# A change to a kernel

A Trainium2 kernel in raw Bass. Each change is traced through the code before it is run; then its result is given, and at the end why.

## The inputs

From the reference program:

~~~python
kernel_name = 'mk_xattn_seq_d2_seqx_r8_7bf2e2'
~~~

The reference program's inputs, by name, type and shape:

~~~text
x: float32 [4, 512, 160]
ctx_768: float32 [4, 77, 96]
L0_xattn_Wq: float32 [160, 160]
L0_xattn_Wk: float32 [96, 160]
L0_xattn_Wv: float32 [96, 160]
L0_xattn_Wq_ca: float32 [4, 160]
L0_xattn_Wk_ca: float32 [96, 160]
L0_xattn_Wv_ca: float32 [96, 160]
L0_xattn_Wout: float32 [160, 160]
L0_xattn_b_out: float32 [160]
L1_xattn_g1: float32 [160]
L1_xattn_be1: float32 [160]
L1_xattn_wq1: float32 [160, 1280]
L1_xattn_wk1: float32 [160, 1280]
L1_xattn_wv1: float32 [160, 1280]
L1_xattn_wo1: float32 [1280, 160]
L1_xattn_bo1: float32 [160]
L1_xattn_g2: float32 [160]
L1_xattn_be2: float32 [160]
L1_xattn_wq2: float32 [160, 1280]
L1_xattn_wk2: float32 [96, 1280]
L1_xattn_wv2: float32 [96, 1280]
L1_xattn_wo2: float32 [1280, 160]
L1_xattn_bo2: float32 [160]
L1_xattn_g3: float32 [160]
L1_xattn_be3: float32 [160]
L1_xattn_w_ff1: float32 [160, 1280]
L1_xattn_b_ff1: float32 [1280]
L1_xattn_w_ff2: float32 [640, 160]
L1_xattn_b_ff2: float32 [160]
~~~

## The kernel

This version passes the check below. Parts that the changes do not touch are left out, as marked.

~~~python
from contextlib import ExitStack
import numpy as np
import concourse.bass as bass
from concourse import mybir
F32 = mybir.dt.float32
F32R = mybir.dt.float32r
ALU = mybir.AluOpType
ACT = mybir.ActivationFunctionType
AX_X = mybir.AxisListType.X
B, S, D = 4, 512, 160
P = 128
QT = S // P
DT = D - P
SK, CTX = 77, 96
NCA = 4
SE = SK - NCA
H0, HD0, HP = 8, 20, 32
G = H0 * HP // P
HG = H0 // G
# ... lines 20 to 29 left out
        self.sem = ctx.enter_context(nc.semaphore(name))
        self.per, self.credit, self.step = per, credit, step
    def at(self, b, k):
        return (b * self.per + (k + 1) + self.credit) * self.step
# ... lines 34 to 40 left out
        sb = lambda n, s, d=F32: ctx.enter_context(nc.sbuf_tensor(name + n, s, d))
# ... lines 42 to 48 left out
        self.half = sb("half", [P, QT])
        self.eps = sb("eps", [P, QT])
        self.rstd = sb("rstd", [P, QT])
        sig = lambda n, per, credit=0: Signal(ctx, nc, name + n, per, credit)
# ... lines 53 to 65 left out
        self.before, self.gain, self.shift = i * B, gain, shift
        self.x, self.hat, self.full, self.full_tail = store.x, store.hat, store.full, store.full_tail
        self.hi, self.lo, self.tail, self.stats = store.hi, store.lo, store.tail, store.stats
        self.moments, self.veps, self.half, self.eps = store.moments, store.veps, store.half, store.eps
# ... lines 70 to 150 left out
    def project(self, pe, bank, w, c0, n=P):
# ... lines 152 to 156 left out
    def project_tokens(self, pe, bank, w, c0, q, n=P):
# ... lines 158 to 165 left out
class Split:
    LOADS, ROUNDED, REST = 4, 2, 2
    def __init__(self, ctx, nc, name):
        sb = lambda n, s: ctx.enter_context(nc.sbuf_tensor(name + n, s, F32R))
# ... lines 170 to 184 left out
def selfattn(nc, block, x, ident, ln, next_ln, w_q, w_k, w_v, w_o, bias_o, banks):
    NU = NPAIR * QT
# ... lines 187 to 190 left out
    RING = 8
# ... lines 192 to 199 left out
    with ExitStack() as ctx:
        sb = lambda n, s, d=F32: ctx.enter_context(nc.sbuf_tensor("sa_" + n, s, d))
        sig = lambda n, per, credit=0, step=1: Signal(ctx, nc, "sa_" + n, per, credit, step)
# ... lines 203 to 205 left out
        probs = sb("probs", [P, 2, 2, QT, S])
        turned = sb("turned", [P, 2, 2, S])
# ... lines 208 to 211 left out
        b_scores, b_turn, b_out, b_proj = [banks.pair(0), banks.pair(2)], banks[4:6], banks[6], banks[7]
        s_q = sig("q_projected", NPAIR, 2)
        s_k = sig("k_projected", NPAIR, 2)
        s_v = sig("v_projected", NPAIR, 2)
# ... lines 216 to 229 left out
        s_pv = sig("pv_made", NU, 6 * QT)
        s_att = sig("att_copied", NPAIR, 1)
        s_o = sig("out_projected", 2, 2)
        s_bias = sig("bias_added", 1)
        s_x = sig("x_updated", 2, 2)
# ... lines 235 to 240 left out
        def _(pe):
# ... lines 242 to 247 left out
            def project_v(b, j, bank=b_proj):
                for t in range(2):
                    last = ln.project_tokens(pe, bank[:, t * 2 * P:(t + 1) * 2 * P], w_v, j // 2 * 2 * P, j % 2 * 2 + t, 2 * P)
                last.then_inc(s_v.sem, 1)
# ... lines 252 to 262 left out
            def scores(b, u):
# ... lines 264 to 269 left out
                for i, (a, c) in enumerate(((0, 0), (1, 0), (0, 1))):
                    for e in range(2):
                        rows = slice(e * HD, (e + 1) * HD)
# ... lines 273 to 275 left out
            def turns(b, u):
# ... lines 277 to 279 left out
                for e in range(2):
                    if u == 0:
                        pe.wait_ge(s_x.sem, s_x.at(b, e - 2))
# ... lines 283 to 286 left out
            def pv(b, u):
# ... lines 288 to 297 left out
                last.then_inc(s_pv.sem, 1)
# ... lines 299 to 319 left out
            def batch(b, more):
                for d in range(ND):
# ... lines 322 to 327 left out
                    if d == TURN_MAIN:
                        norm.turn_main(pe, nb, ident, b_proj, lambda: pe.wait_ge(s_klo.sem, s_klo.at(b, d // 2 + 2)))
                    if d == TURN_TAIL:
                        norm.turn_tail(pe, nb, ident, b_proj, lambda: pe.wait_ge(s_klo.sem, s_klo.at(b, d // 2 + 2)))
# ... lines 332 to 348 left out
                for q in range(1, QT):
                    last = project_out(q, 0, NPAIR)
                    if q % 2 == 1:
                        last.then_inc(s_o.sem, 1)
            over_batches(pe, batch)
        @block.scalar
        def _(act):
# ... lines 356 to 365 left out
            def round_k(b, j, bank=b_proj):
                act.wait_ge(s_k.sem, s_k.at(b, j))
                act.copy(k_parts[:, j % 2, 0, :], bank).then_inc(s_khi.sem, 1)
# ... lines 369 to 376 left out
            def copy_att(b, j):
                act.wait_ge(s_pv.sem, s_pv.at(b, QT * j + QT - 1))
                act.wait_ge(s_o.sem, s_o.at(b, -1))
                act.copy(att[:, j, :], b_out).then_inc(s_att.sem, 1)
            def copy_turned(b, u):
                act.wait_ge(s_turn.sem, s_turn.at(b, 2 * u + 1))
                act.wait_ge(s_pv.sem, s_pv.at(b, u - 2))
                act.copy(turned[:, u % 2, 1, :], b_turn[1]).then_inc(s_evac_act.sem, 1)
# ... lines 385 to 415 left out
        def _(dve):
# ... lines 417 to 422 left out
            def rest_q(b, j, bank=b_proj):
                dve.wait_ge(s_qhi.sem, s_qhi.at(b, j))
                dve.scalar_tensor_tensor(out=q_parts[:, j % 2, 1, :], in0=bank, scalar=SCALE1, in1=q_parts[:, j % 2, 0, :].bitcast(F32),
                                         op0=ALU.mult, op1=ALU.subtract).then_inc(s_qlo.sem, 1)
# ... lines 427 to 429 left out
            def copy_v(b, j, bank=b_proj):
                dve.wait_ge(s_v.sem, s_v.at(b, j))
                dve.wait_ge(s_pv.sem, s_pv.at(b, 2 * QT * (V_BEFORE[j // 2] + 1) - 1))
# ... lines 433 to 439 left out
            def copy_turned(b, u):
                dve.wait_ge(s_turn.sem, s_turn.at(b, 2 * u))
                dve.wait_ge(s_pv.sem, s_pv.at(b, u - 2))
                dve.tensor_copy(turned[:, u % 2, 0, :], b_turn[0]).then_inc(s_evac.sem, 1)
            def update(b):
                for half in range(2):
                    dve.wait_ge(s_o.sem, s_o.at(b, half))
# ... lines 447 to 449 left out
                    dve.tensor_tensor(xt, b_turn[half][:, 0:2 * D], xt, ALU.add).then_inc(s_x.sem, 1)
# ... lines 451 to 490 left out
        def _(pool):
            def scale(b, u):
# ... lines 493 to 495 left out
                for e in range(2):
                    pool.tensor_scalar(probs[:, j % 2, e, q, :], probs[:, j % 2, e, q, :], inverse[:, u % RING, e:e + 1], 1.0,
                                       ALU.mult, ALU.mult).then_inc(s_norm.sem, 1)
            def add_bias(b):
                pool.wait_ge(ln.s_hat.sem, ln.s_hat.at(ln.before + b, QT - 1))
                xt = x[:, bass.ds(b * QT, QT), :]
                pool.tensor_tensor(xt, xt, bias_o[:].unsqueeze(1).broadcast_to([P, QT, D]), ALU.add).then_inc(s_bias.sem, 1)
# ... lines 503 to 516 left out
        return lambda eng: eng.wait_ge(s_x.sem, s_x.at(B - 1, 1))
OUT_LAG = 7
class Turns:
    BANKS = (2, 3)
    def __init__(self, ctx, nc, units, delta):
        self.items = []
        for s in range(units + OUT_LAG):
            self.items += Turns.of_slot(s, units, delta)
        self.s_made = ctx.enter_context(nc.semaphore("ad_turn_bank_filled"))
        self.s_act = ctx.enter_context(nc.semaphore("ad_turn_bank_copied_act"))
        self.s_dve = ctx.enter_context(nc.semaphore("ad_turn_bank_copied_dve"))
    @staticmethod
    def of_slot(s, units, delta):
        b, k = divmod(s, QT)
# ... lines 531 to 551 stand in the diff
        n = self.items.index(item) - 2
        if n >= 0:
            self.wait_copied(pe, self.items[n])
    def wait_made(self, eng, item):
        eng.wait_ge(self.s_made, self.items.index(item) + 1)
    def copied(self, item):
        return self.s_dve if Turns.by_vector(item) else self.s_act
    def wait_copied(self, eng, item):
        same = [i for i in self.items if Turns.by_vector(i) == Turns.by_vector(item)]
        eng.wait_ge(self.copied(item), same.index(item) + 1)
def adapter(nc, t, x, ident, ctx_t, banks, splits, raws, later, last, next_ln):
    w = lambda n: t["L0_xattn_" + n]
    with ExitStack() as ctx:
        sb = lambda n, s, d=F32: ctx.enter_context(nc.sbuf_tensor("ad_" + n, s, d))
        sig = lambda n, per=1, credit=0, step=1: Signal(ctx, nc, "ad_" + n, per, credit, step)
        HC = H0 * HP
        NP = H0 // 2
# ... lines 569 to 575 stand in the diff
        wk, wv, wk_ca, wv_ca = (sb(n, [CTX, H0, HP]) for n in ("wk", "wv", "wk_ca", "wv_ca"))
        wq_ca = sb("wq_ca", [NCA, H0, HP])
        b_o = sb("b_out", [P, D])
        expand = sb("expand", [CTX, S])
        own = sb("own", [P, G, H0])
        context = sb("context", [SK, B, CTX])
        tokens = sb("tokens", [NCA, B, CTX])
        x_pad = sb("x_pad", [P, 3, QT, H0, HP])
        x_t = sb("x_t", [P, 2, G, S])
        q_t = sb("q_t", [P, 2, G, S])
        q1 = sb("q1", [P, G, B, CTX])
# ... lines 587 to 604 stand in the diff
        columns = lambda c: slice(c * (INNER // B), (c + 1) * (INNER // B))
        chunks = {3 + n: divmod(n, B) for n in range(B * len(splits))}
        flat = lambda tile: tile.rearrange("p a b -> p (a b)")
# ... lines 608 to 614 stand in the diff
            ("ident", "first_x", "other_x", "weights", "wq", "out_weights", "raw", "later", "last", "context"))
        s_zero = ctx.enter_context(nc.semaphore("ad_cleared"))
        s_zero_pad = ctx.enter_context(nc.semaphore("ad_pad_cleared"))
# ... lines 618 to 621 left out
        s_q1p = sig("token_queries_projected")
        s_q1 = sig("token_queries_copied")
# ... lines 624 to 631 stand in the diff
        s_k2 = sig("token_keys_spread", B)
        s_s1 = sig("scores1_made")
# ... lines 634 to 650 left out
        s_sub = sig("shifted")
        s_exp = sig("exp_made")
# ... lines 653 to 660 stand in the diff
        block = ctx.enter_context(nc.Block())
        @block.sync
        def _(sp):
            rows = t["ctx_768"]
            tiles = t["x"].rearrange("b (q p) d -> p (b q) d", p=P)
            by_head = lambda ap: ap.rearrange("r (h c) -> r h c", h=H0)
            to = lambda h: slice(HP * (h % HG), HP * (h % HG) + HD0)
            sp.dma_start(ident[:], t["ident"]).then_inc(s_ident, 16)
            sp.dma_start(context[:], rows.rearrange("b k c -> k b c")).then_inc(s_ctx, 16)
            sp.dma_start(tokens[:], rows[:, SE:SK, :].rearrange("b k c -> k b c")).then_inc(s_ctx, 16)
            sp.dma_start(x[:, 0:QT, :], tiles[:, 0:QT, :]).then_inc(s_in, 16)
            sp.dma_start(own[:], t["own"]).then_inc(s_w, 16)
            sp.wait_ge(s_zero, 5)
            for tile, name in ((wq_ca, "Wq_ca"), (wk, "Wk"), (wk_ca, "Wk_ca"), (wv_ca, "Wv_ca"), (wv, "Wv")):
                sp.dma_start(tile[:, :, 0:HD0], by_head(w(name))).then_inc(s_w, 16)
            sp.wait_ge(s_zero, 7)
            for h in range(H0):
                sp.dma_start(wq[to(h), h // HG, :, 0:HD0], by_head(w("Wq")[h * HD0:(h + 1) * HD0, :])).then_inc(s_wq, 16)
            sp.dma_start(x[:, QT:, :], tiles[:, QT:, :]).then_inc(s_xrest, 16)
            for h in range(H0):
                sp.dma_start(wo[to(h), h // HG, :], w("Wout")[h * HD0:(h + 1) * HD0, :]).then_inc(s_wo, 16)
            sp.dma_start(b_o[:], w("b_out").unsqueeze(0).broadcast_to([P, D])).then_inc(s_wo, 16)
            sp.dma_start(expand[:], t["expand"]).then_inc(s_wo, 16)
# ... lines 684 to 693 left out
        def _(pe):
            next_ln.start_tensor(pe)
            def turn_x(b, g):
# ... lines 697 to 702 left out
                last.then_inc(ring.s_made, 1)
            def project_queries(b, g):
                item = ("queries", b, g)
                pe.wait_ge(s_wq, 16 * H0)
# ... lines 707 to 712 left out
                last.then_inc(ring.s_made, 1)
            def scores1(s):
# ... lines 715 to 723 left out
                for e in range(2):
                    g, j = divmod(2 * p + e, HG)
                    rows = slice(j * HP, (j + 1) * HP)
                    last = pe.matmul(banks[e][0:CTX, :], q1[rows, g, b, :], x_t[rows, b % 2, g, :], start=True, stop=True)
                last.then_inc(s_s1.sem, 1)
            def turn_probs1(s, e):
# ... lines 730 to 732 left out
                for k in range(QT):
                    last = pe.transpose(ring.bank(banks, item)[:, k * CTX:(k + 1) * CTX],
                                        probs1[:, (2 * s + e) % 4, k * P:(k + 1) * P], ident[0:CTX, 0:CTX])
                last.then_inc(ring.s_made, 1)
# ... lines 737 to 743 stand in the diff
                    for j in range(HG):
                        last = pe.matmul(b_token[j * HP:(j + 1) * HP, g * CTX:(g + 1) * CTX], x_pad[:, b % 3, k, HG * g + j, :],
                                         turned1[:, j, k, :], start=(k == 0), stop=(k == QT - 1))
                last.then_inc(s_pv1.sem, 1)
            def project_hs1(b):
                pe.wait_ge(s_hs1.sem, s_hs1.at(b, 0))
                for g in range(G):
                    for k in range(G):
                        last = pe.matmul(b_token[:, g * CTX:(g + 1) * CTX], flat(wq[:, k, g * HG:(g + 1) * HG, :]), hs1[:, k, :],
                                         start=(k == 0), stop=(k == G - 1))
                last.then_inc(s_q2p.sem, 1)
            def scores2(b):
                pe.wait_ge(s_q2.sem, s_q2.at(b, 0))
                pe.wait_ge(s_k2.sem, s_k2.at(0, b))
                for g in range(G):
                    last = pe.matmul(b_token[0:CTX, g * HG * NCA:(g + 1) * HG * NCA], q2[:, g, :],
                                     k2_diag[:, b, g, :, :].rearrange("p h k -> p (h k)"), start=True, stop=True)
                last.then_inc(s_s2.sem, 1)
            def expand_probs2(b):
                item = ("expanded", b, 0)
# ... lines 764 to 778 stand in the diff
                    for g in range(G):
                        ring.wait_copied(pe, ("queries", b, g))
                    pe.wait_ge(s_kd.sem, s_kd.at(b, 0))
                if u > 0:
                    pe.wait_ge(s_sub.sem, s_sub.at(u - 1, 0))
                for g in range(G):
# ... lines 785 to 820 stand in the diff
                last = pe.transpose(b_token[0:CTX, b * SK:(b + 1) * SK], context[:, b, :], ident[0:SK, 0:SK])
            last.then_inc(s_cturn.sem, 1)
# ... lines 823 to 825 left out
            for g in range(G):
                last = pe.matmul(b_small[:, g, 0:B * CTX], flat(wq_ca[:, g * HG:(g + 1) * HG, :]), flat(tokens[:]), start=True, stop=True)
            last.then_inc(s_q1p.sem, 1)
            pe.wait_ge(s_ct.sem, s_ct.at(0, 0))
            for g in range(G):
                cols = slice(g * HG, (g + 1) * HG)
                own_tokens = ctx_t[:, :, SE:SK]
                pe.matmul(b_s1[:, g, 0:NK], flat(wk[:, cols, :]), ctx_t[:, :, 0:SE], start=True, stop=True)
                pe.matmul(b_s1[:, g, NK:NK + B * NCA], flat(wk_ca[:, cols, :]), own_tokens, start=True, stop=True)
                last = pe.matmul(b_s1[:, g, NK + B * NCA:NK + 2 * B * NCA], flat(wv_ca[:, cols, :]), own_tokens, start=True, stop=True)
            last.then_inc(s_kp.sem, 1)
# ... lines 837 to 847 stand in the diff
                if 1 <= s < NU:
                    scores1(s)
# ... lines 850 to 856 left out
                if 0 <= s - OUT_LAG < NU - 3:
                    project_out(s - OUT_LAG)
# ... lines 859 to 868 stand in the diff
                if k == 0 and 1 <= b <= B:
                    products1(b - 1, 1)
                if k == 1 and 1 <= b <= B:
                    scores2(b - 1)
                if k == 1 and b + 1 < B:
# ... lines 874 to 881 stand in the diff
                    pe.wait_ge(s_exp1.sem, s_exp1.at(NU - 1, 1))
                    next_ln.turn(pe, 0, ident, banks[0:2], lambda i: None)
# ... lines 884 to 886 left out
        def _(act):
            next_ln.start_scalar(act)
            def copy_turned1(s, e):
# ... lines 890 to 894 left out
                act.copy(turned1[:, (2 * p + e) % HG, :, :].rearrange("p k c -> p (k c)"), ring.bank(banks, item)[:, 0:QT * CTX]).then_inc(ring.s_act, 1)
# ... lines 896 to 902 left out
            def exp(u):
                p = probs[:, u % 2, :, :, :].rearrange("p g h k -> p (g h k)")
                act.wait_ge(s_sub.sem, s_sub.at(u, 0))
                act.activation(p, p, ACT.Exp).then_inc(s_exp.sem, 1)
# ... lines 907 to 920 stand in the diff
                if b >= 2:
                    act.wait_ge(s_s.sem, s_s.at((b - 2) * QT + QT - 1, 0))
                act.activation(q_t[:, b % 2, g, :], ring.bank(banks, item), ACT.Copy, scale=SCALE0).then_inc(ring.s_act, 1)
            def copy_x(b):
# ... lines 925 to 929 left out
                act.copy(x_t[:, b % 2, 0, :], ring.bank(banks, item)).then_inc(ring.s_act, 1)
            def copy_hs1(b):
# ... lines 932 to 934 left out
                act.copy(flat(hs1[:]), b_token[:, 0:G * CTX]).then_inc(s_hs1.sem, 1)
            def copy_q2(b):
# ... lines 937 to 939 left out
                act.activation(flat(q2[:]), b_token[:, 0:G * CTX], ACT.Copy, scale=SCALE0).then_inc(s_q2.sem, 1)
            def exp2(b):
                act.wait_ge(s_sub2.sem, s_sub2.at(b, 0))
# ... lines 943 to 951 stand in the diff
            act.wait_ge(s_q1p.sem, s_q1p.at(0, 0))
            act.activation(q1[:].rearrange("p g b c -> p g (b c)"), b_small[:, :, 0:B * CTX], ACT.Copy, scale=SCALE0).then_inc(s_q1.sem, 1)
            exp1(0, 0)
            exp1(0, 1)
            for g in range(G):
# ... lines 957 to 968 stand in the diff
                    copy_turned1(s - 1, 0)
# ... lines 970 to 987 left out
                if k == 1 and b + 1 < B:
# ... lines 989 to 998 stand in the diff
                    act.wait_ge(s_later, 16 * len(later))
                    next_ln.scale_and_round(act, 0, banks[0:2], lambda eng: None)
        @block.vector
# ... lines 1002 to 1008 stand in the diff
                    dve.wait_ge(s_pv1.sem, s_pv1.at(b - 3, 1))
                dve.tensor_copy(x_pad[:, b % 3, :, :, 0:HD0].rearrange("p q h c -> p (q h) c"),
                                x[:, b * QT:(b + 1) * QT, :].rearrange("p q (h c) -> p (q h) c", h=H0)).then_inc(s_pad.sem, 1)
            def copy_x(b):
# ... lines 1013 to 1017 left out
                dve.tensor_copy(x_t[:, b % 2, 1, :], ring.bank(banks, item)).then_inc(ring.s_dve, 1)
# ... lines 1019 to 1026 left out
            def shift(u):
                s4 = b_small[:, :, 0:HG * SE].rearrange("p g (h k) -> p g h k", h=HG)
                m = top[:, u % 2, :].rearrange("p (g h) -> p g h", g=G)
                dve.wait_ge(s_s.sem, s_s.at(u, 0))
# ... lines 1031 to 1049 stand in the diff
                    dve.wait_ge(s_bias.sem, s_bias.at(u // QT, 0))
                dve.tensor_tensor(x[:, u, :], out_of(u), x[:, u, :], ALU.add).then_inc(s_x.sem, 1)
            s3 = b_token[0:CTX, 0:HT].rearrange("p (h k) -> p h k", h=H0)
            spread = lambda tile: tile[:].unsqueeze(2).broadcast_to([CTX, H0, NCA])
            def shift2(b):
# ... lines 1055 to 1059 left out
                dve.tensor_tensor(probs2[:], s3, spread(top2), ALU.subtract).then_inc(s_sub2.sem, 1)
            def finish2(b):
                dve.wait_ge(s_exp2.sem, s_exp2.at(b, 0))
                dve.tensor_reduce(total2[:], probs2[:], AX_X, ALU.add).then_inc(s_sum2.sem, 1)
# ... lines 1064 to 1066 left out
                dve.tensor_tensor(probs2[:], probs2[:], spread(inverse2), ALU.mult).then_inc(s_norm2.sem, 1)
# ... lines 1068 to 1072 left out
            for g in range(G):
                each = b_s1[:, g, B * SK:B * SK + B * NCA].rearrange("p (b t) -> p b t", b=B)
                dve.tensor_tensor(v2_t[:, g, :, :, :], each.unsqueeze(2).broadcast_to([P, B, H0, NCA]),
                                  own[:, g, :].unsqueeze(1).unsqueeze(3).broadcast_to([P, B, H0, NCA]), ALU.mult).then_inc(s_v2t.sem, 1)
# ... lines 1077 to 1079 left out
            for s in range(SLOTS):
# ... lines 1081 to 1088 left out
                if 0 <= s - OUT_LAG < NU - 3:
                    update(s - OUT_LAG)
                if 0 <= u < NU:
                    shift(u)
# ... lines 1093 to 1103 stand in the diff
                    dve.wait_ge(s_x.sem, s_x.at(QT - 1, 0))
                    next_ln.statistics(dve, 0)
# ... lines 1106 to 1111 left out
        @block.gpsimd
        def _(pool):
# ... lines 1114 to 1119 stand in the diff
                if b >= 2:
# ... lines 1121 to 1126 stand in the diff
                pool.tensor_tensor(xb, xb, b_o[:].unsqueeze(1).broadcast_to([P, QT, D]), ALU.add).then_inc(s_bias.sem, 1)
            pool.wait_ge(s_w, 16 * N_W)
            pool.wait_ge(s_ka.sem, s_ka.at(0, 0))
            spread_keys(0)
            for b in range(B):
                c = B * SE + b * NCA
                pool.tensor_tensor(k2_diag[:, b, :, :, :], each(k_all[:, :, c:c + NCA]).broadcast_to([P, G, HG, NCA]),
                                   mask.unsqueeze(1).unsqueeze(3).broadcast_to([P, G, HG, NCA]), ALU.mult).then_inc(s_k2.sem, 1)
            for s in range(SLOTS):
                b, k = divmod(s, QT)
                u = s - DELTA
                if s < NU:
                    pool.wait_ge(s_inv1.sem, s_inv1.at(s, 0))
                    for e in range(2):
                        i = (2 * s + e) % 4
                        pool.tensor_scalar(probs1[:, i, :], probs1[:, i, :], inverse1[:, i:i + 1], 1.0, ALU.mult, ALU.mult).then_inc(s_norm1.sem, 1)
                if 0 <= u < NU:
                    pr = probs[:, u % 2, :, :, :].rearrange("p g h k -> p (g h) k")
                    pool.wait_ge(s_inv.sem, s_inv.at(u, 0))
                    pool.tensor_tensor(pr, pr, inverse[:, u % 2, :].unsqueeze(2).broadcast_to([P, H0, SE]), ALU.mult).then_inc(s_norm.sem, 1)
                if s in chunks:
                    i, c = chunks[s]
# ... lines 1149 to 1154 stand in the diff
                    pool.wait_ge(s_wo, 16 * N_WO)
                if k == 3 and b < B:
# ... lines 1157 to 1159 left out
class Folded:
    WIDTH = 119
    STARTS = tuple(range(0, H1 * SK, WIDTH))
    TILES = len(STARTS)
    CHUNKS = 4
    CH = H1 // CHUNKS
    EVEN = CH * SK + 1
    def __init__(self, ctx, nc):
        sb = lambda n, s, d: ctx.enter_context(nc.sbuf_tensor("fold_" + n, s, d))
# ... lines 1169 to 1171 left out
    def rows(self, i):
        return min(self.WIDTH, H1 * SK - self.STARTS[i])
    def pair(self, tile, j):
        at = lambda h: h // self.CH * self.EVEN + h % self.CH * SK
        first, step = at(2 * j), at(2 * j + 1) - at(2 * j)
        both = tile.rearrange("p b c k -> p b (c k)")[:, :, first:first + 2 * step]
# ... lines 1178 to 1185 left out
def crossattn(nc, block, x, x_ready, ident, ctx_t, ln, next_ln, wq_t, w_k, w_v, w_o, folded, bias_o, banks, next_w, next_parts, later):
# ... lines 1187 to 1190 left out
    HH = H1 // 2
    CH = folded.CH
    RING = 3
    GROUPS = [list(range(i, min(i + QT, folded.TILES))) for i in range(0, folded.TILES, QT)]
    NG = len(GROUPS)
# ... lines 1196 to 1198 left out
    with ExitStack() as ctx:
        sb = lambda n, s, d=F32: ctx.enter_context(nc.sbuf_tensor("ca_" + n, s, d))
        sig = lambda n, per, credit=0, step=1: Signal(ctx, nc, "ca_" + n, per, credit, step)
        k_t = sb("k_t", [P, BUFS, N])
        v_t = sb("v_t", [P, BUFS, N])
        probs = sb("probs", [P, RING, 2, HH, SK])
        turned = sb("turned", [folded.WIDTH, folded.TILES, P])
# ... lines 1206 to 1212 left out
        b_scores, b_turn, b_out = [banks.pair(0), banks.pair(2)], banks[4:6], banks[6:8]
        s_kp = sig("k_made", NPAIR)
        s_vp = sig("v_made", NPAIR)
        s_k = sig("k_copied", NPAIR, 1)
        s_v = sig("v_copied", NPAIR, 1)
# ... lines 1218 to 1238 left out
        s_pv = sig("products_made", NG, NG)
        s_bias = sig("bias_added", 1)
        s_x = sig("x_updated", 1, 2)
# ... lines 1242 to 1246 left out
        half = lambda e: slice(e * HD, (e + 1) * HD)
# ... lines 1248 to 1274 left out
        def _(sp):
            for j in range(NPAIR):
                sp.wait_ge(s_u0.sem, s_u0.at(0, j))
                sp.wait_ge(s_u1.sem, s_u1.at(0, j))
                for e in range(2):
                    for i, p, k, n in folded.pieces(2 * j + e):
                        sp.dma_start(folded.values[p:p + n, :, i, :], stage[j % BUFS][k:k + n, e, :, :]).then_inc(s_placed[j % BUFS], 16)
# ... lines 1282 to 1287 left out
        def _(pe):
# ... lines 1289 to 1293 left out
            def values(j):
                pe.wait_ge(s_v.sem, s_v.at(0, j - 1))
                pe.matmul(b_v[:, 0:N], w_v[:, cols(j)], all_keys, start=True, stop=True).then_inc(s_vp.sem, 1)
# ... lines 1297 to 1307 left out
            def outputs(j, part):
                if part == 0:
                    pe.wait_ge(s_v.sem, s_v.at(0, j))
# ... lines 1311 to 1346 left out
            def products(t, g):
                if t == 0 and g == 0:
                    for j in range(NPAIR - BUFS, NPAIR):
                        pe.wait_ge(s_placed[j % BUFS], placed(j))
                if g == 0:
                    pe.wait_ge(s_x.sem, s_x.at(t - 2, 0))
                pe.wait_ge(s_evac.sem, s_evac.at(t, g))
                for i in GROUPS[g]:
                    w = folded.rows(i)
                    last = pe.matmul(b_out[t % 2][:, 0:D], turned[0:w, i, :], folded.values[0:w, t // QT, i, :],
                                     start=(i == 0), stop=(i == folded.TILES - 1))
                last.then_inc(s_pv.sem, 1)
# ... lines 1359 to 1380 left out
            for t in range(NT):
# ... lines 1382 to 1385 left out
                if t % QT == TURN_AT:
                    norm, nb = following(t // QT)
                    norm.turn_main(pe, nb, ident, turn_bank(t, "main"), lambda: wait_turn_bank(pe, t, "main"))
                    norm.turn_tail(pe, nb, ident, turn_bank(t, "tail"), lambda: wait_turn_bank(pe, t, "tail"))
# ... lines 1390 to 1401 left out
        def copy_outputs(copy, eng, j, part, done):
# ... lines 1403 to 1405 left out
            copy(stage[j % BUFS][:, :, batches[part], :].rearrange("p e b d -> p e (b d)"), b_u[0:SK, :, 0:two * D]).then_inc(done.sem, 1)
        @block.scalar
        def _(act):
# ... lines 1409 to 1418 left out
            def copy_turned(t, g):
                act.wait_ge(s_turn.sem, s_turn.at(t, g))
                act.wait_ge(s_pv.sem, s_pv.at(t - 1, g))
                if t == 0 and g == 0:
                    act.wait_ge(s_placed[(NPAIR - BUFS) % BUFS], placed(NPAIR - BUFS))
                n = len(GROUPS[g])
                w = max(folded.rows(i) for i in GROUPS[g])
                to = turned[0:w, GROUPS[g][0]:GROUPS[g][0] + n, :].rearrange("p i q -> p (i q)")
                act.copy(to, turn_bank(t, g)[0:w, 0:n * P]).then_inc(s_evac.sem, 1)
            copy_keys(0)
            for j in range(NPAIR):
                act.wait_ge(s_main.sem, s_main.at(0, j))
                act.copy(by_head(folded.hi[:], j), by_batch(b_main)).then_inc(s_hi.sem, 1)
                act.wait_ge(s_tail.sem, s_tail.at(0, j))
                act.copy(by_head(folded.tail[:], j), by_batch(b_tail[0:3 * DT])).then_inc(s_hi.sem, 1)
# ... lines 1434 to 1464 left out
        def _(dve):
# ... lines 1466 to 1469 left out
            def copy_values(j):
                dve.wait_ge(s_vp.sem, s_vp.at(0, j))
                dve.wait_ge(s_u.sem, s_u.at(0, 2 * (j - 2) + 1))
                dve.tensor_copy(v_t[:, j % BUFS, :], b_v[:, 0:N]).then_inc(s_v.sem, 1)
            def shift(t, u):
# ... lines 1475 to 1483 left out
                dve.tensor_tensor(p, s4, m.unsqueeze(3).broadcast_to([P, 2, CH, SK]), ALU.subtract).then_inc(s_sub.sem, 1)
            def invert(t, u):
                dve.wait_ge(s_exp.sem, s_exp.at(t, u))
                dve.tensor_reduce(total[:, t % RING, u, :], probs[:, t % RING, u, :, :], AX_X, ALU.add).then_inc(s_sum.sem, 1)
                dve.wait_ge(s_sum.sem, s_sum.at(t, u))
                dve.reciprocal(inverse[:, t % RING, u, :], total[:, t % RING, u, :]).then_inc(s_inv.sem, 1)
            def update(t):
                dve.wait_ge(s_pv.sem, s_pv.at(t, NG - 1))
# ... lines 1492 to 1570 left out
        return Handover(parts=lambda eng: (eng.wait_ge(s_rounded.sem, s_rounded.at(B - 1, Split.ROUNDED - 1)),
                                           eng.wait_ge(s_rest.sem, s_rest.at(B - 1, Split.REST - 1))),
                        loaded=lambda eng: eng.wait_ge(s_later, 16 * len(later)),
                        updated=lambda eng: eng.wait_ge(s_x.sem, s_x.at(NT - 1, 0)))
def feedfwd(nc, block, cross, x, ident, ln, w_1, b_1, w_2, bias_o, banks, out):
    with ExitStack() as ctx:
        sb = lambda n, s, d=F32: ctx.enter_context(nc.sbuf_tensor("ff_" + n, s, d))
        sig = lambda n, per, credit=0, step=1: Signal(ctx, nc, "ff_" + n, per, credit, step)
        gate = sb("gate", [P, 2, S])
        h = sb("h", [P, NF, S])
        b_gate, b_a, b_out, b_ln = banks[0:2], banks[2:4], banks[4:6], banks[6:8]
# ... lines 1582 to 1585 left out
        s_o = sig("out_projected", 2, 1)
        s_bias = sig("bias_added", 1)
        s_x = sig("x_updated", QT, QT)
# ... lines 1589 to 1683 left out
        self.parts, self.loaded, self.updated = parts, loaded, updated
# ... lines 1685 to 1693 left out
def build(nc, t, out):
    w = lambda n: t["L1_xattn_" + n]
    with ExitStack() as ctx:
        psum = ctx.enter_context(nc.psum_tensor("banks", [P, 8, 512], F32))
        banks = Banks(psum)
        keep = lambda n, s, d=F32: ctx.enter_context(nc.sbuf_tensor(n, s, d))
        x = keep("x", [P, B * QT, D])
        ident = keep("ident", [P, P])
        ctx_t = keep("ctx_t", [CTX, B, SK])
# ... lines 1703 to 1726 left out
        with ExitStack() as folding:
            folded = Folded(folding, nc)
# ... lines 1729 to 1747 left out
~~~

## The check

Each version is built for the chip and then run in the instruction-level simulator with its race detector on. The run must end, and the outputs must be finite and agree with the reference within bounds. A version can fail by a data race, a semaphore race, a deadlock, NaN or inf, wrong values, a read of memory that it has not written, or a refusal by the build. The simulator fills memory that was never written with NaN and refuses most reads of bytes that still belong to an earlier tile.

## Change 1, to the kernel above

~~~diff
--- before.py
+++ after.py
@@ -531,21 +531,21 @@
         u = s - delta
         out = [("x", 0, g) for g in range(G)] + [("queries", 0, g) for g in range(G)] if s == 0 else []
         out += [("probs1", s - 1, e) for e in range(2)] if 1 <= s <= units else []
-        out += [("probs", u - 1, g) for g in range(G)] if 1 <= u <= units else []
+        out += [("probs", u - 1, 0)] if 1 <= u <= units else []
         if k == 0 and b + 1 < B:
             out += [("x", b + 1, g) for g in range(G)]
         if k == 1 and b + 1 < B:
             out += [("queries", b + 1, 0)]
         if k == 2 and 1 <= b <= B:
             out += [("expanded", b - 1, 0)]
-        if k == 2 and b == 0:
-            out += [("token_outputs", 0, 0)]
+        if k == 3 and b < B:
+            out += [("folded", b, i) for i in range(2)]
         if k == 3 and b + 1 < B:
             out += [("queries", b + 1, 1)]
         return out
     @staticmethod
     def by_vector(item):
-        return item[0] in ("x", "probs") and item[2] == 1
+        return item[0] == "folded" or item[0] == "x" and item[2] == 1
     def bank(self, banks, item):
         return banks[Turns.BANKS[self.items.index(item) % 2]]
     def wait_free(self, pe, item):
@@ -569,7 +569,10 @@
         NU = B * QT
         DELTA = 1
         SLOTS = NU + DELTA + 3
-        HR = 5
+        TR = 5
+        CH = -(-(H0 * SE) // P)
+        REST = H0 * SE - (CH - 1) * P
+        STEP = HG * SE + P
         HT = H0 * NCA
         wq = sb("wq", [P, G, H0, HP])
         wo = sb("wo", [P, G, D])
@@ -587,18 +590,18 @@
         k_all = sb("k_all", [P, G, B * SK])
         k_diag = sb("k_diag", [P, 2, G, HG, SE])
         k2_diag = sb("k2_diag", [P, B, G, HG, NCA])
-        v_all = sb("v_all", [SE, B, HC])
+        v_all = sb("v_all", [P, G, B * SE])
+        v_diag = sb("v_diag", [P, G * STEP])
+        folded = sb("folded", [P, 2, CH, D])
         v2_t = sb("v2_t", [P, G, B, H0, NCA])
-        v2_out = sb("v2_out", [P, D])
         probs = sb("probs", [P, 2, G, HG, SE])
-        turned = sb("turned", [SE, 2, G, HG * P])
+        turned = sb("turned", [P, TR, (CH - 1) * P])
+        turned_end = sb("turned_end", [P, 2, QT, P])
         probs1 = sb("probs1", [CTX, 4, S])
         turned1 = sb("turned1", [P, HG, QT, CTX])
         hs1 = sb("hs1", [P, G, CTX])
         q2 = sb("q2", [P, G, CTX])
         probs2 = sb("probs2", [CTX, H0, NCA])
-        probs2x = sb("probs2x", [P, S])
-        heads = sb("heads", [P, HR, G, P])
         negmax1, total1, inverse1 = (sb(n, [CTX, 4]) for n in ("negmax1", "total1", "inverse1"))
         top, total, inverse = (sb(n, [P, 2, H0]) for n in ("top", "total", "inverse"))
         top2, total2, inverse2 = (sb(n, [CTX, H0]) for n in ("top2", "total2", "inverse2"))
@@ -608,7 +611,7 @@
         ring = Turns(ctx, nc, NU, DELTA)
         NK = B * SE
         b_s1, b_small, b_token, b_out = banks.pair(0), banks.pair(5), banks[7], banks[4]
-        OUT = G * P
+        OUT = P
         out_banks = {NU - 3: banks[5], NU - 2: banks[6]}
         out_of = lambda u: out_banks.get(u, b_out)[:, OUT:OUT + D]
         s_ident, s_in, s_xrest, s_w, s_wq, s_wo, s_raw, s_later, s_last, s_ctx = (ctx.enter_context(nc.semaphore(f"ad_{n}_loaded")) for n in
@@ -624,8 +627,9 @@
         s_kp = sig("keys_projected")
         s_ka = sig("keys_copied")
         s_v2t = sig("token_values_spread", G)
-        s_vp = sig("values_projected", 2)
-        s_v = sig("values_copied", 2)
+        s_vp = sig("values_projected", G)
+        s_v = sig("values_copied", G)
+        s_vd = sig("values_spread")
         s_pad = sig("x_padded")
         s_bias = sig("bias_added")
         s_kd = sig("keys_spread")
@@ -653,8 +657,8 @@
         s_sum = sig("sum_made")
         s_inv = sig("inverse_made")
         s_norm = sig("probs_scaled")
-        s_pv = sig("products_made")
-        s_heads = sig("heads_copied")
+        s_end = sig("end_turned")
+        s_end_copied = sig("end_copied")
         s_o = sig("out_projected")
         s_x = sig("x_updated")
         N_W, N_WO = 6, H0 + 2
@@ -737,7 +741,7 @@
             def products1(b, g):
                 ring.wait_copied(pe, ("probs1", b * NP + 2 * g + 1, 1))
                 if b == 0 and g == 0:
-                    pe.wait_ge(s_v.sem, s_v.at(0, 1))
+                    pe.wait_ge(s_v.sem, s_v.at(0, G - 1))
                 if b > 0 and g == 0:
                     pe.wait_ge(s_sub2.sem, s_sub2.at(b - 1, 0))
                 for k in range(QT):
@@ -764,15 +768,26 @@
                 pe.wait_ge(s_wo, 16 * N_WO)
                 pe.wait_ge(s_norm2.sem, s_norm2.at(b, 0))
                 ring.wait_free(pe, item)
-                pe.matmul(ring.bank(banks, item)[b * HT:(b + 1) * HT, :], flat(probs2[:]), expand[:], start=True, stop=True).then_inc(ring.s_made, 1)
-            def token_outputs():
-                item = ("token_outputs", 0, 0)
+                pe.matmul(ring.bank(banks, item)[P - HT:P, :], flat(probs2[:]), expand[:], start=True, stop=True).then_inc(ring.s_made, 1)
+            def fold_values(b):
+                at = lambda i: slice(i % 3 * D, (i % 3 + 1) * D)
+                of_group = lambda g, i, n: v_diag[:, (i + g) * P:(i + g) * P + n]
                 pe.wait_ge(s_wo, 16 * N_WO)
-                ring.wait_free(pe, item)
-                for g in range(G):
-                    last = pe.matmul(ring.bank(banks, item)[:, 0:D], v2_t[:, g, :, :, :].rearrange("p b h t -> p (b h t)"), wo[:, g, :],
-                                     start=(g == 0), stop=(g == G - 1))
-                last.then_inc(ring.s_made, 1)
+                pe.wait_ge(s_vd.sem, s_vd.at(b, 0))
+                for half, parts in enumerate(((0, 1, 2), (3, 4))):
+                    item = ("folded", b, half)
+                    ring.wait_free(pe, item)
+                    bank = ring.bank(banks, item)
+                    for i in parts:
+                        groups = [g for g in range(G) if g * HG * SE < (i + 1) * P and (g + 1) * HG * SE > i * P]
+                        n = P if i < CH - 1 else P - HT
+                        for g in groups:
+                            last = pe.matmul(bank[0:n, at(i)], of_group(g, i, n), wo[:, g, :], start=(g == groups[0]), stop=(g == groups[-1]))
+                    if half == 1:
+                        for g in range(G):
+                            last = pe.matmul(bank[P - HT:P, at(CH - 1)], v2_t[:, g, b, :, :].rearrange("p h t -> p (h t)"), wo[:, g, :],
+                                             start=(g == 0), stop=(g == G - 1))
+                    last.then_inc(ring.s_made, 1)
             def scores(u):
                 b, q = divmod(u, QT)
                 if q == 0:
@@ -785,36 +800,31 @@
                     last = pe.matmul(b_small[:, g, 0:HG * SE], q_t[:, b % 2, g, q * P:(q + 1) * P],
                                      k_diag[:, b % 2, g, :, :].rearrange("p h k -> p (h k)"), start=True, stop=True)
                 last.then_inc(s_s.sem, 1)
-            def turn_probs(u, g):
-                item = ("probs", u, g)
+            def turn_probs(u):
+                item = ("probs", u, 0)
+                flat_probs = probs[:, u % 2, :, :, :].rearrange("p g h k -> p (g h k)")
                 pe.wait_ge(s_norm.sem, s_norm.at(u, 0))
                 ring.wait_free(pe, item)
-                for j in range(HG):
-                    last = pe.transpose(ring.bank(banks, item)[0:SE, j * P:(j + 1) * P], probs[:, u % 2, g, j, :], ident[:])
+                for i in range(CH - 1):
+                    last = pe.transpose(ring.bank(banks, item)[:, i * P:(i + 1) * P], flat_probs[:, i * P:(i + 1) * P], ident[:])
                 last.then_inc(ring.s_made, 1)
-            def products(u):
-                b = u // QT
-                for g in range(G):
-                    ring.wait_copied(pe, ("probs", u, g))
-                if u >= OUT_LAG - DELTA - 2:
-                    pe.wait_ge(s_x.sem, s_x.at(u - (OUT_LAG - DELTA - 2), 0))
-                for g in range(G):
-                    for j in range(HG):
-                        h = g * HG + j
-                        last = pe.matmul(b_out[j * HP:(j + 1) * HP, g * P:(g + 1) * P], v_all[:, b, h * HP:(h + 1) * HP],
-                                         turned[:, u % 2, g, j * P:(j + 1) * P], start=True, stop=True)
-                last.then_inc(s_pv.sem, 1)
+                if u > 0:
+                    pe.wait_ge(s_end_copied.sem, s_end_copied.at(u - 1, 0))
+                pe.transpose(b_out[0:REST, 0:P], flat_probs[:, (CH - 1) * P:H0 * SE], ident[:]).then_inc(s_end.sem, 1)
             def project_out(u):
                 b, q = divmod(u, QT)
-                rows = slice(b * HT, (b + 1) * HT)
-                pe.wait_ge(s_heads.sem, s_heads.at(min(u + 3, NU - 1), 0))
+                ring.wait_copied(pe, ("probs", u, 0))
+                pe.wait_ge(s_end_copied.sem, s_end_copied.at(u, 0))
+                if 1 <= u < NU - 3:
+                    pe.wait_ge(s_x.sem, s_x.at(u - 1, 0))
                 if u == NU - 1:
                     pe.wait_ge(s_x.sem, s_x.at(NU - QT, 0))
                 if q == 0:
                     ring.wait_copied(pe, ("expanded", b, 0))
-                for g in range(G):
-                    pe.matmul(out_of(u), heads[:, u % HR, g, :], wo[:, g, :], start=(g == 0), stop=False)
-                pe.matmul(out_of(u), probs2x[rows, q * P:(q + 1) * P], v2_out[rows, :], start=False, stop=True).then_inc(s_o.sem, 1)
+                    ring.wait_copied(pe, ("folded", b, 1))
+                for i in range(CH - 1):
+                    pe.matmul(out_of(u), turned[:, u % TR, i * P:(i + 1) * P], folded[:, b % 2, i, :], start=(i == 0), stop=False)
+                pe.matmul(out_of(u), turned_end[:, b % 2, q, :], folded[:, b % 2, CH - 1, :], start=False, stop=True).then_inc(s_o.sem, 1)
             pe.wait_ge(s_ident, 16)
             pe.wait_ge(s_ctx, 32)
             for b in range(B):
@@ -837,11 +847,8 @@
             scores1(0)
             for g in range(G):
                 project_queries(0, g)
-            for b in range(B):
-                bank = (b_out, b_token)[b // 2]
-                last = pe.matmul(bank[0:SE, b % 2 * HC:(b % 2 + 1) * HC], ctx_t[:, b, 0:SE], flat(wv[:]), start=True, stop=True)
-                if b % 2 == 1:
-                    last.then_inc(s_vp.sem, 1)
+            for g, bank in enumerate((b_out, b_token)):
+                pe.matmul(bank[:, 0:NK], flat(wv[:, g * HG:(g + 1) * HG, :]), ctx_t[:, :, 0:SE], start=True, stop=True).then_inc(s_vp.sem, 1)
             for s in range(SLOTS):
                 b, k = divmod(s, QT)
                 u = s - DELTA
@@ -859,10 +866,7 @@
                 if 0 <= u < NU:
                     scores(u)
                 if 0 <= u - 1 < NU:
-                    turn_probs(u - 1, 0)
-                    turn_probs(u - 1, 1)
-                if 0 <= u - 2 < NU:
-                    products(u - 2)
+                    turn_probs(u - 1)
                 if k == 0 and b + 1 < B:
                     turn_x(b + 1, 0)
                     turn_x(b + 1, 1)
@@ -874,8 +878,8 @@
                     project_queries(b + 1, 0)
                 if k == 2 and 1 <= b <= B:
                     expand_probs2(b - 1)
-                if s == 2:
-                    token_outputs()
+                if k == 3 and b < B:
+                    fold_values(b)
                 if k == 3 and b + 1 < B:
                     project_queries(b + 1, 1)
                 if s == NU + 1:
@@ -907,14 +911,9 @@
             def copy_turned(u):
                 item = ("probs", u, 0)
                 ring.wait_made(act, item)
-                if u >= 2:
-                    act.wait_ge(s_pv.sem, s_pv.at(u - 2, 0))
-                act.copy(turned[:, u % 2, 0, :], ring.bank(banks, item)[0:SE, :]).then_inc(ring.s_act, 1)
-            def copy_heads(u):
-                act.wait_ge(s_pv.sem, s_pv.at(u, 0))
-                if u >= HR:
-                    act.wait_ge(s_o.sem, s_o.at(u - HR, 0))
-                act.copy(flat(heads[:, u % HR, :, :]), b_out[:, 0:G * P]).then_inc(s_heads.sem, 1)
+                if u >= TR:
+                    act.wait_ge(s_o.sem, s_o.at(u - TR, 0))
+                act.copy(turned[:, u % TR, :], ring.bank(banks, item)).then_inc(ring.s_act, 1)
             def copy_queries(b, g):
                 item = ("queries", b, g)
                 ring.wait_made(act, item)
@@ -943,9 +942,11 @@
                 act.activation(flat(probs2[:]), flat(probs2[:]), ACT.Exp).then_inc(s_exp2.sem, 1)
             def copy_expanded(b):
                 item = ("expanded", b, 0)
-                rows = slice(b * HT, (b + 1) * HT)
+                rows = slice(P - HT, P)
                 ring.wait_made(act, item)
-                act.copy(probs2x[rows, :], ring.bank(banks, item)[rows, :]).then_inc(ring.s_act, 1)
+                if b >= 2:
+                    act.wait_ge(s_o.sem, s_o.at((b - 2) * QT + QT - 1, 0))
+                act.copy(flat(turned_end[rows, b % 2, :, :]), ring.bank(banks, item)[rows, :]).then_inc(ring.s_act, 1)
             act.wait_ge(s_cturn.sem, s_cturn.at(0, 0))
             act.copy(ctx_t[:].rearrange("p b k -> p (b k)"), b_token[0:CTX, 0:B * SK]).then_inc(s_ct.sem, 1)
             copy_x(0)
@@ -957,12 +958,10 @@
                 copy_queries(0, g)
             for i, bank in enumerate((b_out, b_token)):
                 act.wait_ge(s_vp.sem, s_vp.at(0, i))
-                act.copy(flat(v_all[:, 2 * i:2 * i + 2, :]), bank[0:SE, 0:2 * HC]).then_inc(s_v.sem, 1)
+                act.copy(v_all[:, i, :], bank[:, 0:NK]).then_inc(s_v.sem, 1)
             for s in range(SLOTS):
                 b, k = divmod(s, QT)
                 u = s - DELTA
-                if 0 <= u - 3 < NU:
-                    copy_heads(u - 3)
                 if k == 1 and 1 <= b <= B:
                     copy_hs1(b - 1)
                 if 1 <= s <= NU:
@@ -989,10 +988,6 @@
                     copy_queries(b + 1, 0)
                 if k == 2 and 1 <= b <= B:
                     copy_expanded(b - 1)
-                if s == 2:
-                    item = ("token_outputs", 0, 0)
-                    ring.wait_made(act, item)
-                    act.copy(v2_out[:], ring.bank(banks, item)[:, 0:D]).then_inc(ring.s_act, 1)
                 if k == 3 and b + 1 < B:
                     copy_queries(b + 1, 1)
                 if s == NU + 1:
@@ -1002,7 +997,8 @@
         def _(dve):
             next_ln.start_vector(dve)
             dve.memset(x_pad[:], 0.0).then_inc(s_zero_pad, 1)
-            dve.wait_ge(s_zero_pad, 1)
+            dve.memset(turned_end[:], 0.0).then_inc(s_zero_pad, 1)
+            dve.wait_ge(s_zero_pad, 2)
             dve.wait_ge(s_in, 16)
             def pad_x(b):
                 if b >= 3:
@@ -1031,19 +1027,27 @@
                 dve.tensor_reduce(m, s4, AX_X, ALU.max).then_inc(s_max.sem, 1)
                 dve.wait_ge(s_max.sem, s_max.at(u, 0))
                 if u >= 2:
-                    ring.wait_made(dve, ("probs", u - 2, 1))
+                    dve.wait_ge(s_end.sem, s_end.at(u - 2, 0))
                 dve.tensor_tensor(probs[:, u % 2, :, :, :], s4, m.unsqueeze(3).broadcast_to([P, G, HG, SE]), ALU.subtract).then_inc(s_sub.sem, 1)
             def inverses(u):
                 dve.wait_ge(s_exp.sem, s_exp.at(u, 0))
                 dve.tensor_reduce(total[:, u % 2, :], probs[:, u % 2, :, :, :].rearrange("p g h k -> p (g h) k"), AX_X, ALU.add).then_inc(s_sum.sem, 1)
                 dve.wait_ge(s_sum.sem, s_sum.at(u, 0))
                 dve.reciprocal(inverse[:, u % 2, :], total[:, u % 2, :]).then_inc(s_inv.sem, 1)
-            def copy_turned(u):
-                item = ("probs", u, 1)
-                ring.wait_made(dve, item)
-                if u >= 2:
-                    dve.wait_ge(s_pv.sem, s_pv.at(u - 2, 0))
-                dve.tensor_copy(turned[:, u % 2, 1, :], ring.bank(banks, item)[0:SE, :]).then_inc(ring.s_dve, 1)
+            def copy_end(u):
+                b, q = divmod(u, QT)
+                dve.wait_ge(s_end.sem, s_end.at(u, 0))
+                if u >= 2 * QT:
+                    dve.wait_ge(s_o.sem, s_o.at(u - 2 * QT, 0))
+                dve.tensor_copy(turned_end[0:REST, b % 2, q, :], b_out[0:REST, 0:P]).then_inc(s_end_copied.sem, 1)
+            def copy_folded(b):
+                if b >= 2:
+                    dve.wait_ge(s_o.sem, s_o.at((b - 2) * QT + QT - 1, 0))
+                for half in range(2):
+                    item = ("folded", b, half)
+                    ring.wait_made(dve, item)
+                    n = min(3, CH - 3 * half)
+                    dve.tensor_copy(flat(folded[:, b % 2, 3 * half:3 * half + n, :]), ring.bank(banks, item)[:, 0:n * D]).then_inc(ring.s_dve, 1)
             def update(u):
                 dve.wait_ge(s_o.sem, s_o.at(u, 0))
                 if u % QT == 0:
@@ -1093,11 +1097,13 @@
                 if s < NU:
                     inverses1(s)
                 if 0 <= u - 1 < NU:
-                    copy_turned(u - 1)
+                    copy_end(u - 1)
                 if 0 <= u < NU:
                     inverses(u)
                 if k == 0 and b + 1 < B:
                     copy_x(b + 1)
+                if k == 3 and b < B:
+                    copy_folded(b)
                 if k == 3 and b + 2 < B:
                     pad_x(b + 2)
                 if s == NU - 2:
@@ -1114,6 +1120,8 @@
             next_ln.start_gpsimd(pool)
             for tile in (wq_ca, wk, wk_ca, wv, wv_ca, wq, wo):
                 pool.memset(tile[:], 0.0).then_inc(s_zero, 1)
+            pool.memset(v_diag[:], 0.0).then_inc(s_zero, 1)
+            pool.wait_ge(s_zero, 8)
             each = lambda ap: ap.unsqueeze(2)
             mask = own[:, 0, 0:HG]
             def spread_keys(b):
@@ -1121,6 +1129,12 @@
                     pool.wait_ge(s_s.sem, s_s.at((b - 2) * QT + QT - 1, 0))
                 pool.tensor_tensor(k_diag[:, b % 2, :, :, :], each(k_all[:, :, b * SE:(b + 1) * SE]).broadcast_to([P, G, HG, SE]),
                                    mask.unsqueeze(1).unsqueeze(3).broadcast_to([P, G, HG, SE]), ALU.mult).then_inc(s_kd.sem, 1)
+            def spread_values(b):
+                if b > 0:
+                    ring.wait_made(pool, ("folded", b - 1, 1))
+                pool.tensor_tensor(v_diag[:].rearrange("p (g c) -> p g c", g=G)[:, :, 0:HG * SE].rearrange("p g (h k) -> p g h k", h=HG),
+                                   each(v_all[:, :, b * SE:(b + 1) * SE]).broadcast_to([P, G, HG, SE]),
+                                   mask.unsqueeze(1).unsqueeze(3).broadcast_to([P, G, HG, SE]), ALU.mult).then_inc(s_vd.sem, 1)
             def add_bias(b):
                 xb = x[:, b * QT:(b + 1) * QT, :]
                 pool.wait_ge(s_pad.sem, s_pad.at(b, 0))
@@ -1149,6 +1163,9 @@
                     pool.wait_ge(s_rounded.sem, s_rounded.at(s - 3, 1))
                     splits[i][1].rest(pool, raws[i], columns(c), s_rest.sem, s_rest.at(s - 3, 0))
                     pool.wait_ge(s_rest.sem, s_rest.at(s - 3, 1))
+                if k == 1 and b < B:
+                    pool.wait_ge(s_v.sem, s_v.at(0, G - 1))
+                    spread_values(b)
                 if k == 2 and b + 1 < B:
                     spread_keys(b + 1)
                 if s == 3:
~~~

### Trace

1. The diff, hunk by hunk.
- `Turns.of_slot`: one `probs` item per unit. `token_outputs` goes and two `folded` items arrive at k == 3. `by_vector` changes.
- Constants: TR=5, CH=ceil(584/128)=5, REST=72, STEP=292+128=420.
- Tiles: `v_all` reshaped; `v_diag`, `folded` and `turned_end` added; `turned` enlarged; `heads`, `probs2x` and `v2_out` removed.
- `OUT` moves from 256 to 128, so bank 4 holds an end transpose in columns 0:128 and an output in 128:288.
- Semaphores: `s_pv` and `s_heads` go; `s_end`, `s_end_copied` and `s_vd` arrive.
- PE: `products` is removed, `fold_values` added, `turn_probs` and `project_out` rewritten, value projection split by group.
- ACT: `copy_heads` goes; `copy_turned` and `copy_expanded` are retargeted.
- DVE: second memset, `copy_end`, `copy_folded`, and a new wait in `shift`.
- Pool: `v_diag` memset, `wait_ge(s_zero, 8)`, `spread_values`.

2. Does `v_diag` indexing pick the right columns? Group g starts at 420g. Flat column c of group 1 sits at 420+(c-292)=c+128, which is `(i + g) * P`. For i=2, g=0 reads 256:384 (data to 291, then zeros) and g=1 reads 384:512 (zeros to 419, then data). For i=4, n=96, g=1 reads 640:736, with data to 711 and then zeros, inside 840. The zeros come from the Pool memset, fenced by `pool.wait_ge(s_zero, 8)`; seven tiles plus one make 8. The indexing is correct.

3. Are all of `folded` and `turned_end` written? Half 0 fills 3*160=480 of 512 columns. Half 1 fills columns 0:160 (i=3), then 160:320 in rows 0:96 from `v_diag` and rows 96:128 from `v2_t`. `turned_end` has rows 0:72 from `copy_end`, 96:128 from `copy_expanded`, and 72:96 zero from the memset before `wait_ge(s_zero_pad, 2)`. The v2 group starts only in quadrant 3, so its `start` does not disturb rows 0:96. Shapes and starts at partition 96 are legal; no unwritten read appears.

4. Does the ring order match? Slot 3 lists probs1 e0, probs1 e1, probs, folded 0, folded 1, queries. PE issues `turn_probs`, then `fold_values`, then `project_queries(b + 1, 1)`, in that order. DVE copies x at k=0 and folded at k=3, matching the filtered list. No count is off.

5. Could a reuse wait close a cycle? `copy_turned(u)` runs in slot u+2 and waits for `s_o` of u-5, whose `project_out` stands in slot u+2 ahead of `turn_probs(u)`. `copy_folded(2)` in slot 11 needs s_o(3), issued in slot 10. `copy_expanded(2)` in slot 14 also needs s_o(3). `spread_values(1)` in slot 5 needs folded(0,1), made in slot 3. `project_out(0)` in slot 7 needs expanded(0) from slot 6 and folded(0,1) from slot 3. No cycle is seen.

6. Space: removed or replaced tiles held 4096+640+8192+2048+5120=20096 bytes per partition; the new ones take 2336+3360+6400+10240+4096=26432. Growth is 6336 bytes; the total cannot be formed from the printed lines.

7. Which waits went with the removed blocks? `products(u)` carried `pe.wait_ge(s_x.sem, s_x.at(u - (OUT_LAG - DELTA - 2), 0))`, that is s_x(u-4). Its columns 0:256 of bank 4 were disjoint from the output columns 256:416; this wait kept a PE write off bank 4 while DVE read an output there. `project_out(u)` waited for `s_heads.at(min(u + 3, NU - 1), 0)`, three units past its data need, and kept the ACT reader off the same bank. Does the new code replace either?

8. Slot s=7 by hand. PE issues `project_out(0)` into bank 4, columns 128:288, raising s_o. Then `scores(6)` waits s_sub(5). Then `turn_probs(5)` waits s_norm(5), ring space and s_end_copied(4), and transposes into `b_out[0:REST, 0:P]`, bank 4. On DVE, slot 7 begins its bank 4 work with `update(0)`, reading columns 128:288 of all 128 partitions after s_o(0). Must `update(0)` finish before that transpose?

9. Each PE wait in turn. s_sub(5) is raised by `shift(5)` in DVE slot 6. s_norm(5) follows s_inv(5), also DVE slot 6. s_end_copied(4) is `copy_end(4)`, DVE slot 6. All precede `update(0)` in DVE order, so none implies its end. The ring space is two items back, probs1(6,0), copied by ACT in slot 7; its printed place is just after `copy_hs1`, before the slot's other work. Its extra wait stands in left-out lines, but its ring bank was filled by a transpose that does not depend on `update(0)` in any printed line. Nothing printed orders the transpose after the DVE read.

10. Is this a fault if the columns differ? The Trainium skill's PSUM page says that two engines on one bank and 32-partition quadrant collide whatever the columns, and that guarding must be by bank. Rows 0:72 share quadrants 0 to 2 with the read. This holds for slots 7 through 17.

11. The opposite pair: `project_out(1)` in slot 8 waits s_end_copied(1) and s_x(0). `copy_end(5)`, reading bank 4, stands in DVE slot 7 after `update(0)`, so s_x(0) does not cover it. s_end_copied(1) is far older. The old margin of u+3 has no counterpart here. Left-out PE lines before `project_out` could add an order for this pair only; `project_out`, `scores` and `turn_probs` are adjacent and fully printed for the first pair.

12. Other bank 4 users: the value copy by ACT precedes the ACT copy of probs1(1,0), slot 2, that `turn_probs(0)` waits on, so that start is ordered. `project_out(15)` waits s_x(12), which covers the final reuse.

13. Weighing: the arithmetic, coverage and slot order hold, so wrong values, NaN and deadlock look unlikely; the space total stays open. The unordered PE writes and DVE reads of bank 4, first at slot 7, are the finding. A real overlap depends on timing, since `scores` runs in between, but an order-based detector should object. Forecast: a PSUM bank conflict reported as a data race.

Verdict before the run: it fails with a data race (chance of passing: 24 in 100).

### Result

The version failed with a data race.

~~~text
PsumBankConflict: PSUM bank conflict (core 0): PE WRITE(banks) and the earlier DVE READ(banks) both use PSUM bank 4, partitions 0-31, and nothing orders them: the earlier instruction is DVE instruction #59 and engine PE is only synchronized with DVE instructions through #58.
Prior Instruction I-1537 : DVE TensorCopy wait:S[ad_end_turned]>=5 out=[dt.float32@ad_turned_end_set+512:[[1024, 72], [1, 128]]] in=[dt.float32@banks_set+2048:[[4096, 72], [1, 128]]]  update:S[ad_end_copied]++1
Current Instruction I-469 :  PE Matmult wait:S[ad_turn_bank_copied_dve]>=4 out=[dt.float32@banks_set+2176:[[4096, 128], [1, 160]]] in=[dt.float32@ad_folded_set:[[1600, 128], [1, 160]], dt.float32@ad_turned_set:[[2560, 128], [1, 128]]] start_tensor_calc=True stop_tensor_calc=False tile_size=(128, 128) tile_position=(0, 0) 
~~~

## Trying a fix

Step 11 found this kind of pair. DVE #59, `s_end` at 5, is `copy_end(4)`; the PE write, column 128, is `project_out(0)`, whose `s_end_copied.at(u, 0)` replaced the later `s_heads` wait. It needs unit u+4, capped. Steps 8 and 9's reverse pair needs `s_x(u-5)`.

~~~diff
--- before.py
+++ after.py
@@ -811,9 +811,11 @@
                 if u > 0:
                     pe.wait_ge(s_end_copied.sem, s_end_copied.at(u - 1, 0))
+                if u >= OUT_LAG - DELTA - 1:
+                    pe.wait_ge(s_x.sem, s_x.at(u - (OUT_LAG - DELTA - 1), 0))
                 pe.transpose(b_out[0:REST, 0:P], flat_probs[:, (CH - 1) * P:H0 * SE], ident[:]).then_inc(s_end.sem, 1)
             def project_out(u):
                 b, q = divmod(u, QT)
                 ring.wait_copied(pe, ("probs", u, 0))
-                pe.wait_ge(s_end_copied.sem, s_end_copied.at(u, 0))
+                pe.wait_ge(s_end_copied.sem, s_end_copied.at(min(u + OUT_LAG - DELTA - 2, NU - 1), 0))
                 if 1 <= u < NU - 3:
                     pe.wait_ge(s_x.sem, s_x.at(u - 1, 0))
~~~

Each PE write to bank 4 now follows the last DVE read of the other column range. The `s_x` wait stands after `ring.s_made`, so ACT can still copy, and it names the same slot's `update`, as removed `products` did. The `s_end_copied` wait names the preceding slot's copy. The cap at `NU - 1` matches the old wait. No space is added. A deadlock through left-out lines or a second hidden fault is the remaining risk, judged moderate. Chance of passing: 83 in 100.

The patched version passed the check.

The pass confirms that no reported fault remains. The patch cures both bank 4 pairs by order, giving up overlap of their accesses; the version was not run on a chip. The two waits were tested together, so neither is proven alone. The forecast's "names the preceding slot's copy" fails at u = 12: slot 19 waits for slot 17's `copy_end(15)`. For u = 13 and 14 the output is in banks 5 and 6, so bank 4 needs no longer wait.

## Why change 1 failed

The Trainium skill's PSUM page decides it: two engines collide per bank and quadrant, even at disjoint columns. Before the change, the `s_heads` wait kept outputs off bank 4 while ACT read it, and the `s_x` wait in `products` kept the other PE writes off it while DVE read an output. Where accesses overlap, a chip raises `PSUM_COLLISION` and the read can return wrong data; whether they would overlap here is not run.

The trace in hindsight. The forecast was right. Steps 7 to 11 decided it: two lost waits, and bank 4 guarded by column only. Step 11 has the reported kind of pair but starts at "project_out(1) in slot 8"; the reported pair is one slot earlier, where u = 0 lacks even the `s_x` wait. The pair led with, the transpose of `turn_probs(5)` against `update(0)`, comes later in PE slot 7. By the printed lines it is a second fault, which the message does not report; in the patched version `s_x.at(u - (OUT_LAG - DELTA - 1), 0)` gives s_x(0) at u = 5. Step 11's doubt about left-out PE lines is settled for u = 0: nothing ordered the pair. Step 6's open space total is settled too, since the program was built and ran. Step 10's "guarding must be by bank" is stricter than the rule, which is by bank and quadrant; the finding does not change, since the accesses share quadrants 0 to 2.

To carry over. When a change puts a second producer or reader into a PSUM bank, or removes a wait that also kept engines apart there, list every pair of engines on that bank and quadrant in both directions, from the first trip, and find the wait that orders each even where the columns are disjoint.
